# A change to a kernel

A Trainium2 kernel in Tile for eight cores. Each change is traced through the code before it is run; then its result is given, and at the end why.

## The inputs

The reference program's inputs, by name, type and shape, before any split over the cores:

~~~text
x: bfloat16 [2708, 128]
adj: bfloat16 [2708, 2708]
L0_gnn_Wq: bfloat16 [128, 128]
L0_gnn_bq: bfloat16 [128]
L0_gnn_Wk: bfloat16 [128, 128]
L0_gnn_bk: bfloat16 [128]
L0_gnn_Wv: bfloat16 [128, 128]
L0_gnn_bv: bfloat16 [128]
L0_gnn_Ws: bfloat16 [128, 128]
L0_gnn_bs: bfloat16 [128]
L0_gnn_Wb: bfloat16 [384, 1]
L1_gnn_msg_w: bfloat16 [128, 256]
L1_gnn_msg_b: bfloat16 [128]
L1_gnn_upd_w: bfloat16 [128, 256]
L1_gnn_upd_b: bfloat16 [128]
L1_gnn_ln_w: bfloat16 [128]
L1_gnn_ln_b: bfloat16 [128]
~~~

## The kernel

This version passes the check below. Parts that the changes do not touch are left out, as marked.

~~~python
import numpy as np
import ml_dtypes
from concourse import mybir
import concourse.bass as bass
N = 2708
D = 128
NP = 8
R = 113
CS = 341
NT = NP * CS
NB = 11
G = NT // NB
GP = CS // NB
TT = 13
NPS = 5
SL = TT * 128
KT = [(0, 5), (5, 9), (9, 13)]
GRP = [([0], 0, 5, 636), ([1, 2], 5, 13, 1020)]
# ... lines 19 to 21 left out
Alu = mybir.AluOpType
Act = mybir.ActivationFunctionType
AX = mybir.AxisListType
F32 = mybir.dt.float32
F16 = mybir.dt.float16
BF = mybir.dt.bfloat16
I32 = mybir.dt.int32
U32 = mybir.dt.uint32
U16 = mybir.dt.uint16
def input_shard_spec():
    return {}
def _consts():
# ... lines 34 to 45 left out
    kk = np.concatenate([np.arange(b - a) for a, b in KT])
    f32[:, 88:101] = p[:, None] + 128 * kk[None, :]
# ... lines 48 to 52 left out
def pieces(a, b):
    return [(o, min(512, b - o)) for o in range(a, b, 512)]
def kernel(tc, ins, outs):
    nc = tc.nc
    V, S, P, PE, SY = nc.vector, nc.scalar, nc.gpsimd, nc.tensor, nc.sync
# ... lines 58 to 61 left out
    with tc.sbuf_pool(name="w", bufs=1) as w, tc.sbuf_pool(name="wk", bufs=2) as wk, \
            tc.psum_pool(name="ps", bufs=1) as ps:
        def psum(tag, shape, dt=F32, bufs=1):
            return ps.tile(shape, dt, name=tag, tag=tag, bufs=bufs)
# ... lines 66 to 69 left out
        xo = w.tile([128, 3, D], BF, name="xo")
        S.dma_start(out=bc[:], in_=db[:, :])
        P.memset(xs[64:96, 2, 512:1024], 0.0)
        P.memset(xo[96:128, :, :], 0.0)
        pid = SY.partition_id()
        SY.dma_start(out=adjt[0][0:R, 0:N], in_=adj[bass.DynSlice(pid, R, 24), :])
        SY.dma_start(out=adjt[1][0:R, 0:N], in_=adj[bass.DynSlice(pid + 8, R, 24), :])
# ... lines 77 to 83 left out
        for t in range(3):
            n = R if t < 2 else 112
            SY.dma_start(out=xo[0:n, t, :], in_=x[bass.DynSlice(pid + 8 * t, n, 24), :])
        SY.dma_start(out=xo[112:113, 2, :], in_=x[bass.DynSlice(lastrow, 1), :])
        Wq = w.tile([128, 2, D], BF, name="Wqs")
        Wk = w.tile([128, D], BF, name="Wk")
        Wv = w.tile([128, D], BF, name="Wv")
        brow = w.tile([1, 5, D], BF, name="brow")
# ... lines 92 to 94 left out
        for k, nm in enumerate(["L0_gnn_bq", "L0_gnn_bs"]):
            SY.dma_start(out=brow[0:1, k, :], in_=ins[nm][:].rearrange("(o f) -> o f", o=1))
        bkc16 = w.tile([128, 1], BF, name="bkc16")
        SY.dma_start(out=bkc16[:], in_=ins["L0_gnn_bk"][:].rearrange("(f o) -> f o", o=1))
        SY.dma_start(out=Wv[:], in_=ins["L0_gnn_Wv"][:, :])
        SY.dma_start(out=brow[0:1, 2, :], in_=ins["L0_gnn_bv"][:].rearrange("(o f) -> o f", o=1))
        Wb3 = w.tile([128, 3, D], BF, name="Wb3")
        SY.dma_start(out=Wb3[:], in_=ins["L0_gnn_Wb"][:, :].rearrange("(k f) o -> (o k) f", k=3).partition_broadcast(128))
        mw = w.tile([128, 256], BF, name="mw")
        uw = w.tile([128, 256], BF, name="uw")
        SY.dma_start(out=mw[:], in_=ins["L1_gnn_msg_w"][:, :])
        SY.dma_start(out=uw[:], in_=ins["L1_gnn_upd_w"][:, :])
        for k, nm in ((3, "L1_gnn_msg_b"), (4, "L1_gnn_upd_b")):
            SY.dma_start(out=brow[0:1, k, :], in_=ins[nm][:].rearrange("(o f) -> o f", o=1))
        lnw = w.tile([128, 2, D], BF, name="lnw")
        SY.dma_start(out=lnw[:, 0, :], in_=ins["L1_gnn_ln_w"][:].partition_broadcast(128))
        SY.dma_start(out=lnw[:, 1, :], in_=ins["L1_gnn_ln_b"][:].partition_broadcast(128))
        pidc = w.tile([128, 1], F32, name="pidc")
        SY.dma_start(out=pidc[:], in_=did[bass.DynSlice(pid, 1), :].rearrange("a b -> (a b)").partition_broadcast(128))
        ident = bc[:, 0:128]
# ... lines 115 to 125 left out
        dum = w.tile([128, 512], BF, name="dum")
        V.memset(dum[:], 0.0)
        sm = ps.tile([128, 512], F32, name="sm")
        pk = ps.tile([128, 512], F32, name="pk")
        pk2 = ps.tile([128, 512], F32, name="pk2")
        pdum = psum("pf", [128, 512], F32, NPS)
        for _ in range(13):
            PE.matmul(pdum[:], dum[:, 0:128], dum[:], start=True, stop=True)
        S.preload_act_table_set("natural_log_exp_and_others")
        for t in range(3):
            V.memset(adjt[t][:, N:NT], 0.0)
        capt = w.tile([128, G], F16, name="capt")
        V.memset(capt[:], CAP - 40.0)
        magic = w.tile([128, 2], F32, name="magic")
        V.memset(magic[:, 0:1], MAGIC)
        V.memset(magic[:, 1:2], -MAGIC)
        onesb = w.tile([1, 128], BF, name="onesb")
        V.memset(onesb[:], 1.0)
        iE0 = w.tile([128, 640], F16, name="iE0")
        P.iota(iE0[:], [[1, 640]], base=0, channel_multiplier=0, allow_small_or_imprecise_dtypes=True)
        iE = w.tile([128, 640], F16, name="iE")
        V.tensor_scalar(iE[:], iE0[:], 0.5, None, Alu.add)
        xT = w.tile([128, NP, CS], BF, name="xT")
        P.memset(xT[:, :, 339:341], 0.0)
# ... lines 150 to 161 stand in the diff
        for t in range(3):
            E = (KT[t][1] - KT[t][0]) * 128
            P.memset(st[t][:, E:E + 1], 1.0)
        wsb = [w.tile([128, G + 1], F16, name=f"wsb{t}") for t in range(3)]
        R2 = [w.tile([128, G + 1], F16, name=f"R2{t}") for t in range(3)]
        for t in range(3):
            P.memset(wsb[t][:, 0:1], 0.0)
            P.memset(R2[t][:, 0:1], 0.0)
        sid = w.tile([128, NB + 1, 128], F16, name="sid")
        for b in range(NB):
            V.tensor_scalar(sid[:, b, :], ident, float(2048 + 2 ** b if b else 2048), None, Alu.mult)
        V.tensor_copy(sid[:, NB, :], ident)
        halfr = w.tile([1, 128 + G], F16, name="halfr")
# ... lines 175 to 184 stand in the diff
            pt = psum("pf", [128, 2, 512], BF, NPS)
            for q in range(2):
                for ct in range(3):
                    n = 128 if ct < 2 else 83
                    PE.transpose(pt[:, q, ct * 128:ct * 128 + n], xs[0:n, ct, (q0 + q) * 128:(q0 + q + 1) * 128],
                                 ident[0:n, 0:n])
            (S.copy if q0 < 4 else V.tensor_copy)(xT[:, q0:q0 + 2, 0:339], pt[:, :, 0:339])
        ST = w.tile([128, SL], F16, name="ST")
        Sm = w.tile([128, TT, 128], BF, name="Sm")
        idxw = w.tile([128, TT * 8], U16, name="idxw")
        Gs = w.tile([128, TT], F32, name="Gs")
        V2 = w.tile([128, TT], F32, name="V2")
        bs = w.tile([128, TT], F32, name="bs")
        ro = w.tile([128, TT, 2], F32, name="ro")
        tot = w.tile([128, 3], F16, name="tot")
        offs = w.tile([128, 3, 3], F32, name="offs")
        R1 = [w.tile([128, 512], F16, name=f"R1{t}") for t in range(3)]
        mask = [w.tile([128, NT], BF, name=f"mask{t}") for t in range(3)]
        def pkv(t):
            return pk2[:, 0:G] if t == 2 else pk[:, t * 256:t * 256 + G]
        clt = [w.tile([128, 640], F16, name=f"cl{t}") for t in range(3)]
        def masks(t):
            V.tensor_scalar(mask[t][0:R, :], adjt[t][0:R, :], 0.0, None, Alu.not_equal)
        def words(t, a=0, b=NB + 2):
            mv = mask[t][0:R, :].rearrange("p (c q) -> p q c", q=8)
            for i in range(a, b):
                if i == 0:
                    PE.matmul(pkv(t), halfr[0:1, 0:128], halfr[0:1, 128:128 + G], start=True, stop=False)
                else:
                    PE.matmul(pkv(t), sid[0:R, i - 1, :], mv[:, :, (i - 1) % NB::NB], start=False, stop=(i == NB + 1))
        def counts(t):
            mf = wk.tile([128, G], F32, name="mf")
            S.activation(mf[:], pkv(t), Act.Identity, bias=magic[:, 0:1], scale=1.0 / 2048)
            with nc.allow_low_precision(reason="counts are integers, exact up to the slot capacity"):
                S.activation(R2[t][:, 1:G + 1], mf[:], Act.Identity, bias=magic[:, 1:2], accum_out=tot[:, t:t + 1])
            P.tensor_scalar(offs[:, t, 2:3], tot[:, t:t + 1], 0.5, None, Alu.mult)
        def prefix(t):
            PE.matmul(sm[:, 2 * t:2 * t + 1], tri, tot[:, t:t + 1], start=True, stop=True)
            PE.matmul(sm[:, 2 * t + 1:2 * t + 2], tri1, tot[:, t:t + 1], start=True, stop=True)
            V.tensor_scalar(offs[:, t, 0:2], sm[:, 2 * t:2 * t + 2], CAP, -CAP, Alu.min, Alu.max)
            P.tensor_copy(R1[t][:, 0:1], offs[:, t, 0:1])
            P.tensor_copy(R3[:, t, 1:2], offs[:, t, 0:1])
        def dist(t):
            k0, k1 = KT[t]
            E = (k1 - k0) * 128
            cl = clt[t]
            S.activation(cl[:, 0:E], iE[:, 0:E], Act.Abs, bias=offs[:, t, 1:2])
        def select(t):
            k0, k1 = KT[t]
            E = (k1 - k0) * 128
            V.tensor_tensor_scan(R1[t][:, 1:G], capt[:, 0:G - 1], R2[t][:, 1:G], offs[:, t, 0:1], Alu.min, Alu.add)
            V.tensor_scalar(ST[:, k0 * 128:k1 * 128], clt[t][:, 0:E], offs[:, t, 2:3], None, Alu.is_lt)
        def starts(t):
            E = (KT[t][1] - KT[t][0]) * 128
            P.tensor_scalar(st[t][:, 0:E], iE0[:, 0:E], offs[:, t, 0:1], None, Alu.is_equal)
        def diffs(t):
            V.scalar_tensor_tensor(wsb[t][:, 1:G + 1], pkv(t), 1.0 / 2048, R2[t][:, 1:G + 1], Alu.mult, Alu.subtract)
            V.tensor_tensor(R1[t][:, G:2 * G], wsb[t][:, 1:G + 1], wsb[t][:, 0:G], Alu.subtract)
        def fetch(t, a, b):
            for k in range(a, b):
                lh = ST[:, k * 128:(k + 1) * 128]
                pf = psum("pf", [128, 512], F32, NPS)
                PE.matmul(pf[:, 0:2 * G], lh, R1[t][:, 0:2 * G], start=True, stop=False)
                PE.matmul(pf[:, G:2 * G], lh, R2[t][:, 0:G], start=False, stop=True)
                sg = wk.tile([128, G], BF, name="sg", bufs=3)
                S.activation(sg[:], pf[:, 0:G], Act.Sign, bias=ebias[:, k:k + 1], scale=-1.0,
                             accum_out=Gs[:, k:k + 1])
                jk = wk.tile([128, G], BF, name="jk")
                V.scalar_tensor_tensor(jk[:], sg[:], 1.0, pf[:, G:2 * G], Alu.add, Alu.mult,
                                       accum_out=V2[:, k:k + 1])
        def rowof(t):
            k0, k1 = KT[t]
            for k in range(k0, k1):
                PE.matmul(sm[:, 8 + 2 * k:10 + 2 * k], ST[:, k * 128:(k + 1) * 128], R3[:, t, :], start=True, stop=True)
            V.tensor_copy(ro[:, k0:k1, :], sm[:, 8 + 2 * k0:8 + 2 * k1].rearrange("p (t c) -> p t c", c=2))
        def decode(grp):
            tiles, k0, k1, gn = grp
            T = k1 - k0
            sl = slice(k0, k1)
            Vi = wk.tile([128, 8], I32, name="Vi")
            V.tensor_scalar(Vi[:, 0:T], V2[:, sl], 1024.0, 1023.5, Alu.mult, Alu.add)
            kin = wk.tile([128, 8], F32, name="kin")
            V.tensor_tensor(kin[:, 0:T], ecol[:, sl], ro[:, sl, 1], Alu.subtract)
            yield
            cx = wk.tile([128, 8], I32, name="cx")
            V.tensor_scalar(cx[:, 0:T], Vi[:, 0:T], 11, None, Alu.arith_shift_right)
            bits = wk.tile([128, 8, NB], I32, name="bits")
            V.tensor_tensor(bits[:, 0:T, :], Vi[:, 0:T].unsqueeze(2).to_broadcast([128, T, NB]),
                            shf[:, 0:T, :], Alu.logical_shift_right)
            yield
            V.tensor_scalar(bits[:, 0:T, :], bits[:, 0:T, :], 1, None, Alu.bitwise_and)
            V.tensor_tensor(kin[:, 0:T], kin[:, 0:T], cx[:, 0:T], Alu.subtract)
            yield
            cb_ = wk.tile([128, 8, NB], F32, name="cb_")
            V.tensor_tensor_scan(cb_[:, 0:T, :].rearrange("p t b -> p (t b)"), nfirst[:, 0:T * NB],
                                 bits[:, 0:T, :].rearrange("p t b -> p (t b)"), 0.0, Alu.mult, Alu.add)
            yield
            V.tensor_tensor(cb_[:, 0:T, :], cb_[:, 0:T, :], kin[:, 0:T].unsqueeze(2).to_broadcast([128, T, NB]),
                            Alu.is_le)
            yield
            V.tensor_reduce(bs[:, sl], cb_[:, 0:T, :], AX.X, Alu.add)
            yield
            jf = wk.tile([128, 8], F16, name="jf")
            V.scalar_tensor_tensor(jf[:, 0:T], Gs[:, sl], NB * 0.5, bs[:, sl], Alu.mult, Alu.add)
            yield
            rw = wk.tile([128, 8, 8], F16, name="rw")
            V.tensor_tensor(rw[:, 0:T, :], jf[:, 0:T].unsqueeze(2).to_broadcast([128, T, 8]),
                            blk.unsqueeze(1).to_broadcast([128, T, 8]), Alu.mult)
            yield
            pw = sm[:, 40 + k0 * 8:40 + k1 * 8]
            PE.matmul(pw[:, 0:T * 8], wrapm, rw[:, 0:T, :].rearrange("p t q -> p (t q)"), start=True, stop=True)
            V.tensor_scalar(idxw[:, k0 * 8:k1 * 8], pw[:, 0:T * 8], float(NB * (G - 2) // 2), float(NT - 1),
                            Alu.add, Alu.min)
        def gather(grp, table):
            tiles, k0, k1, gn = grp
            P.indirect_copy(xe[:, k0 * 128:k0 * 128 + gn, :], table[:].rearrange("p q (c o) -> p (q c) o", o=1),
                            idxw[:, k0 * 8:k1 * 8], True)
        P.tensor_copy(R3[:, :, 0], rid.to_broadcast([128, 3]))
        Qs = w.tile([128, SL], F16, name="Qs")
# ... lines 304 to 310 stand in the diff
                PE.transpose(pt[:, t * 128:(t + 1) * 128], xo[:, t, :], ident)
            S.copy(xoT[:].rearrange("p t f -> p (t f)"), pt[:, 0:384])
        def queries():
            for a, dst in ((0, qs), (1, xr)):
                pq = psum("pf", [128, 4, 128], F32, NPS)
                PE.matmul(pq[:, 0:3, :], onesb[:], brow[0:1, a:a + 1, :].to_broadcast([1, 3, D]), start=True, stop=False)
                for t in range(3):
                    PE.matmul(pq[:, t, :], xoT[:, t, :], Wq[:, a, :], start=False, stop=(t == 2))
# ... lines 319 to 328 stand in the diff
            for t in tiles:
                a, b = KT[t]
                for (o, n) in pieces(a * 128, b * 128):
                    pq = psum("pf", [128, 512], F32, NPS)
                    PE.matmul(pq[:, 0:n], qs[:, t, :], ST[:, o:o + n], start=True, stop=True)
                    S.copy(Qs[:, o:o + n], pq[:, 0:n])
        M, E = 96, 640
        brk = w.tile([M, E], F32, name="brk")
        def breaks():
            for (o, n) in pieces(0, E):
                pb = psum("pf", [128, 512], F32, NPS)
                mm = []
                for t in range(3):
                    Et = (KT[t][1] - KT[t][0]) * 128
                    f1 = min(o + n, Et)
                    if f1 > o:
                        mm.append((mkw[:, 68 - 32 * t:68 - 32 * t + M], st[t][:, o:f1], slice(0, f1 - o)))
                    r0 = max(o, E - Et)
                    lo, m = E - o - n + 1, o + n - r0
                    mm.append((mkw[:, 64 - 32 * t:64 - 32 * t + M], st[t][:, lo:lo + m][:, ::-1], slice(r0 - o, n)))
                for i, (lh, rh, sl) in enumerate(mm):
                    PE.matmul(pb[0:M, sl], lh, rh, start=(i == 0), stop=(i == len(mm) - 1))
                S.copy(brk[:, o:o + n], pb[0:M, 0:n])
        def onehot(grp):
            tiles, k0, k1, gn = grp
            for k in range(k0, k1, 4):
                m = min(4, k1 - k)
                pt = psum("pf", [128, 8, 128], F16, NPS)
                for j in range(m):
                    PE.transpose(pt[:, j, :], ST[:, (k + j) * 128:(k + j + 1) * 128], sid[:, NB, :])
                S.copy(Sm[:, k:k + m, :], pt[:, 0:m, :])
        bkc = w.tile([128, 1], F32, name="bkc")
        P.tensor_copy(bkc[:], bkc16[:])
        w13 = w.tile([128, D], F32, name="w13")
        w23 = w.tile([128, D], F32, name="w23")
# ... lines 364 to 371 stand in the diff
            V.tensor_tensor(xx[:], xo[:], xr[:], Alu.add)
        x1 = w.tile([128, 3, D], F32, name="x1")
        x1b = w.tile([128, 3, D], BF, name="x1b")
        SC = float(1.0 / np.sqrt(32.0))
        mv0 = w.tile([128, 3, 2], F32, name="mv0")
        rs0 = w.tile([128, 3], F32, name="rs0")
        xeT = xe[:].rearrange("p e o -> p (e o)")
        pr = w.tile([128, SL], BF, name="pr")
        fb = w.tile([M, E], F32, name="fb")
# ... lines 381 to 388 stand in the diff
            for (o, n) in pieces(grp[1] * 128, grp[2] * 128):
                pkk = psum("pf", [128, 512], F32, NPS)
                PE.matmul(pkk[:, 0:n], Wk[:], xeT[:, o:o + n], start=True, stop=True)
                V.scalar_tensor_tensor(pr[:, o:o + n], pkk[:, 0:n], bkc[:], Qs[:, o:o + n], Alu.add, Alu.mult)
        def values(k0, k1):
            for k in range(k0, k1, 4):
                m = min(4, k1 - k)
                pvp = psum("pf", [128, 512], F32, NPS)
                for j in range(m):
                    PE.matmul(pvp[:, j * 128:(j + 1) * 128].rearrange("p (c h) -> p c h", h=4), onesb[:], bvT,
                              start=(j == 0), stop=False)
# ... lines 400 to 406 stand in the diff
                pl = psum("pf", [128, 512], F32, NPS)
                mm = []
                for t in range(3):
                    s0, Et = KT[t][0] * 128, (KT[t][1] - KT[t][0]) * 128
                    f1 = min(o + n, Et)
                    if f1 > o:
                        mm.append((bow[:, 68 - 32 * t:68 - 32 * t + M], pr[:, s0 + o:s0 + f1], slice(0, f1 - o)))
                    r0 = max(o, E - Et)
                    lo, m = E - o - n, o + n - r0
                    mm.append((bow[:, 64 - 32 * t:64 - 32 * t + M], pr[:, s0 + lo:s0 + lo + m][:, ::-1], slice(r0 - o, n)))
# ... lines 417 to 436 stand in the diff
            for t in range(3):
# ... lines 438 to 469 stand in the diff
            st6 = w.tile([128, 3, 6], F32, name="st6")
            for t in range(3):
                V.scalar_tensor_tensor(y[:, t, :], y[:, t, :], z[:, t:t + 1], xx[:, t, :], Alu.mult, Alu.add)
            for t in range(3):
                V.bn_stats(st6[:, t, :], y[:, t, :])
            for t in range(3):
                V.bn_aggr(mv0[:, t, :], st6[:, t, :])
            S.activation(rs0[:], mv0[:, :, 1], Act.Ln, bias=epsc[:])
            S.activation(rs0[:], rs0[:], Act.Exp, scale=-0.5)
            for t in range(3):
# ... lines 480 to 488 stand in the diff
        def edgepos():
            gi = w.tile([128, TT], I32, name="gi")
            V.tensor_scalar(gi[:], Gs[:], 0.5, float(G // 2 - 1), Alu.mult, Alu.add)
            pj = w.tile([128, TT], I32, name="pj")
            V.tensor_scalar(pj[:], gi[:], 1058.0, None, Alu.mult)
            yield
            V.tensor_scalar(pj[:], pj[:], 15, None, Alu.arith_shift_right)
            cj = w.tile([128, TT], F32, name="cj")
            V.scalar_tensor_tensor(cj[:], pj[:], -float(GP), gi[:], Alu.mult, Alu.add)
            yield
            V.scalar_tensor_tensor(cj[:], cj[:], float(NB), bs[:], Alu.mult, Alu.add)
            V.scalar_tensor_tensor(cj[:], cj[:], 8.0, pj[:], Alu.mult, Alu.add)
            yield
            V.tensor_scalar(cj[:], cj[:], float(N - 1), None, Alu.min)
            ir = w.tile([128, TT], F32, name="ir")
            V.tensor_scalar(ir[:], ro[:, :, 0], 24.0, pidc[:], Alu.mult, Alu.add)
            yield
            for t in range(3):
                a, b = KT[t]
                V.tensor_scalar(ir[:, a:b], ir[:, a:b], float(8 * t - 24), 0.0, Alu.add, Alu.max)
            V.tensor_scalar(ir[:], ir[:], float(N - 1), None, Alu.min)
            yield
            V.scalar_tensor_tensor(fi[:], ir[:], float(N), cj[:], Alu.mult, Alu.add)
        ae = w.tile([128, TT], BF, name="ae")
        def indirect():
            for k in range(TT):
                P.indirect_dma_start(out=ae[:, k:k + 1], out_offset=None,
                                     in_=adj[:, :].rearrange("a b -> (a b)").rearrange("(a o) -> a o", o=1),
                                     in_offset=bass.IndirectOffsetOnAxis(ap=fi[:, k:k + 1], axis=0))
        Sa = w.tile([128, TT, 128], BF, name="Sa")
        aef = w.tile([128, TT], F32, name="aef")
        def wsum():
            for (_, k0, k1, gn) in GRP:
# ... lines 522 to 538 stand in the diff
                PE.matmul(pmb[:, t * 128:(t + 1) * 128], onesb[:], brow[0:1, 3, :], start=False, stop=True)
            S.copy(ss[:].rearrange("p t f -> p (t f)"), pmb[:, 0:384])
# ... lines 541 to 599 stand in the diff
            nt = t1 - t0
            with tc.collective(replica_groups=[list(range(8))], shared_outs=[ev[:, t0:t1]], sems=1) as cc:
                (recv,) = cc.sems
                cc.remote_dma_broadcast_einops(ev[:, t0:t1], yo[0:R, t0:t1], remote_sem=recv, repeat="R p t f -> S p t R f")
                cc.wait_inc(recv, 16, acquire=[ev[:, t0:t1]])
            SY.dma_start(out=out[0:2688, :].rearrange("(r t q) c -> r t (q c)", t=3, q=8)[:, t0:t1, :],
                         in_=ev[0:112, t0:t1].rearrange("p t q f -> p t (q f)"))
            a = 2688 + 8 * t0
            n = min(2688 + 8 * t1, N) - a
            SY.dma_start(out=out[a:a + n, :].rearrange("(o a) c -> o (a c)", o=1),
                         in_=ev[112:113, t0:t1].rearrange("p t q f -> p (t q f)")[:, 0:n * D])
        ET = mybir.EngineType
        with tc.manual_schedule(engines={ET.PE, ET.DVE, ET.Activation, ET.Pool}):
            masks(0)
            words(0)
            counts(0)
            masks(1)
            words(1, 0, 7)
            prefix(0)
            words(1, 7)
            dist(0)
            masks(2)
            counts(1)
            diffs(0)
            select(0)
# ... lines 625 to 639 left out
            fetch(0, 3, 4)
            select(2)
            fetch(0, 4, 5)
            rowof(0)
            for q0 in range(0, NP, 2):
                table(q0)
            dA = decode(GRP[0])
            next(dA)
            for k in range(5, 9):
                fetch(1, k, k + 1)
                next(dA)
            rowof(1)
            for k in range(9, 12):
                fetch(2, k, k + 1)
                next(dA)
            for _ in dA:
                pass
            gather(GRP[0], xT)
            fetch(2, 12, 13)
            rowof(2)
            own()
            queries()
            qedge(GRP[0])
            warm(2)
# ... lines 664 to 704 stand in the diff
~~~

## The check

Each version is built for the chip and then run in the instruction-level simulator with its race detector on. The run must end, and the outputs must be finite and agree with the reference within bounds. A version can fail by a data race, a semaphore race, a deadlock, NaN or inf, wrong values, a read of memory that it has not written, or a refusal by the build. The simulator fills memory that was never written with NaN and refuses most reads of bytes that still belong to an earlier tile. Tile gives a tile its slot at its first write; tiles of one tag take their slots in the order in which the code first writes them, while other ready work may be reordered; a deadlock over slots is found when the kernel is built.

## Change 1, to the kernel above

~~~diff
--- before.py
+++ after.py
@@ -150,12 +150,12 @@
         xe = w.tile([128, SL, 1], BF, name="xe")
         for (_, k0, k1, gn) in GRP:
             P.memset(xe[:, k0 * 128 + gn:k1 * 128, :], 0.0)
-        mhalf = w.tile([128, 2], F32, name="mhalf")
+        mhalf = w.tile([128, 3], F32, name="mhalf")
         P.memset(mhalf[:], -0.5)
         epsc = w.tile([128, 1], F32, name="epsc")
         P.memset(epsc[:], 1e-5)
-        x1oT = w.tile([128, CS], BF, name="x1oT")
-        P.memset(x1oT[:, 339:341], 0.0)
+        x1oT = w.tile([64, CS, 2], BF, name="x1oT")
+        P.memset(x1oT[:, 339:341, :], 0.0)
         x1c = w.tile([128, 3, 128], BF, name="x1c")
         P.memset(x1c[:, :, R:128], 0.0)
         st = [w.tile([128, 648], BF, name=f"st{t}") for t in range(3)]
@@ -175,10 +175,13 @@
         P.memset(halfr[0:1, 0:128], -1023.5)
         P.memset(halfr[0:1, 128:128 + G], 1.0)
         R3 = w.tile([128, 3, 2], F16, name="R3")
+        idx2 = w.tile([128, 57], U16, name="idx2")
+        V.memset(idx2[:], 0.0)
         idf = w.tile([128, 96], F32, name="idf")
         V.tensor_copy(idf[:], ident[:, 0:96])
-        def warm(n):
-            pd = psum("pf", [128, 512], F32, NPS)
+        def warm(n, pd=None):
+            if pd is None:
+                pd = psum("pf", [128, 512], F32, NPS)
             for _ in range(n):
                 PE.matmul(pd[:], dum[:, 0:128], dum[:], start=True, stop=True)
         def table(q0):
@@ -304,7 +307,7 @@
         xoT = w.tile([128, 3, 128], BF, name="xoT")
         qs = w.tile([128, 3, D], F16, name="qs")
         xr = w.tile([128, 3, D], F32, name="xr")
-        wT = w.tile([128, 4, D], BF, name="wT")
+        wT = w.tile([128, 5, D], BF, name="wT")
         def own():
             pt = psum("pf", [128, 1024], BF, NPS)
             for t in range(3):
@@ -319,10 +322,11 @@
                 S.copy(dst[:], pq[:, 0:3, :])
         def weights():
             pt = psum("pf", [128, 1024], BF, NPS)
-            for k in range(4):
-                src = (mw if k < 2 else uw)[:, (k % 2) * 128:(k % 2) * 128 + 128]
-                PE.transpose(pt[:, k * 128:(k + 1) * 128], src, ident)
-            S.copy(wT[:].rearrange("p t f -> p (t f)"), pt[:, 0:512])
+            for i, src in enumerate((mw[:, 0:128], uw[:, 0:128], uw[:, 128:256])):
+                PE.transpose(pt[:, i * 128:(i + 1) * 128], src, ident)
+            for f in range(2):
+                PE.transpose(pt[:, (3 + f) * 128:(4 + f) * 128], mwd[:, f, :], ident)
+            S.copy(wT[:].rearrange("p t f -> p (t f)"), pt[:, 0:640])
         Qs = w.tile([128, SL], F16, name="Qs")
         def qedge(grp):
             tiles, k0, k1, gn = grp
@@ -364,8 +368,24 @@
         zx = w.tile([128, 3], F32, name="zx")
         xx = w.tile([128, 3, D], F32, name="xx")
         P.tensor_tensor(w13[:], Wb3[:, 0, :], Wb3[:, 2, :], Alu.add)
+        wvm = w.tile([128, 2, D], F32, name="wvm")
+        wvz = w.tile([128, 4], BF, name="wvz")
+        bvz = w.tile([1, 4], BF, name="bvz")
+        w13h = w13[:].rearrange("p (c h) -> p h c", h=4)
+        P.tensor_tensor(wvm[:, 0, :].rearrange("p (h c) -> p h c", h=4), Wv[:].rearrange("p (h c) -> p h c", h=4),
+                        w13h, Alu.mult)
+        P.tensor_tensor(wvm[0:1, 1, :].rearrange("p (h c) -> p h c", h=4),
+                        brow[0:1, 2, :].rearrange("p (h c) -> p h c", h=4), w13h[0:1], Alu.mult)
         P.tensor_tensor(w23[:], Wb3[:, 1, :], Wb3[:, 2, :], Alu.subtract)
         jk2 = w.tile([128, 3, D], F32, name="jk2")
+        mwd = w.tile([128, 2, 128], BF, name="mwd")
+        for f in range(2):
+            P.tensor_copy(mwd[:, f, :].rearrange("p (r c) -> p r c", r=2),
+                          mw[:, 128 + 64 * f:192 + 64 * f].unsqueeze(1).to_broadcast([128, 2, 64]))
+        def vz():
+            with nc.allow_low_precision(reason="bf16 weights of the gate"):
+                V.tensor_reduce(wvz[:], wvm[:, 0, :].rearrange("p (h c) -> p h c", h=4), AX.X, Alu.add)
+                V.tensor_reduce(bvz[:], wvm[0:1, 1, :].rearrange("p (h c) -> p h c", h=4), AX.X, Alu.add)
         def xrdot():
             for t in range(3):
                 V.scalar_tensor_tensor(jk2[:, t, :], xr[:, t, :], 1.0, w23[:], Alu.mult, Alu.mult, accum_out=zx[:, t:t + 1])
@@ -381,8 +401,8 @@
         fr = w.tile([M, E], F32, name="fr")
         ls = w.tile([128, TT, 4], F32, name="ls")
         d1 = w.tile([128, TT, 4], F32, name="d1")
-        Vs = w.tile([128, TT, 128], BF, name="Vs")
-        pv = w.tile([128, TT, 132], BF, name="pv")
+        Vs = w.tile([128, TT, 132], BF, name="Vs")
+        pv = w.tile([128, TT, 136], BF, name="pv")
         WvT = Wv[:].rearrange("f (h c) -> f c h", h=4)
         bvT = brow[0:1, 2, :].rearrange("o (h c) -> o c h", h=4)
         def product(grp):
@@ -400,7 +420,14 @@
                 for j in range(m):
                     PE.matmul(pvp[:, j * 128:(j + 1) * 128].rearrange("p (c h) -> p c h", h=4),
                               xeT[:, (k + j) * 128:(k + j + 1) * 128], WvT, start=False, stop=(j == m - 1))
-                S.copy(Vs[:, k:k + m, :], pvp[:, 0:m * 128].rearrange("p (k f) -> p k f", f=128))
+                S.copy(Vs[:, k:k + m, 0:128], pvp[:, 0:m * 128].rearrange("p (k f) -> p k f", f=128))
+        def gates():
+            zc = sm[:, 224:224 + 4 * TT]
+            PE.matmul(zc.rearrange("p (k h) -> p k h", h=4), onesb[:], bvz[:].unsqueeze(1).to_broadcast([1, TT, 4]),
+                      start=True, stop=False)
+            for k in range(TT):
+                PE.matmul(zc[:, 4 * k:4 * k + 4], xeT[:, k * 128:(k + 1) * 128], wvz[:], start=False, stop=(k == TT - 1))
+            S.copy(Vs[:, :, 128:132], zc.rearrange("p (k h) -> p k h", h=4))
         def logits():
             prev = BIG
             for (o, n) in pieces(0, E):
@@ -417,20 +444,19 @@
                 for i, (lh, rh, sl) in enumerate(mm):
                     PE.matmul(pl[0:M, sl], lh, rh, start=(i == 0), stop=(i == len(mm) - 1))
                 V.tensor_tensor_scan(fb[:, o:o + n], brk[:, o:o + n], pl[0:M, 0:n], prev, Alu.add, Alu.max)
+                S.copy(fr[:, E - o - n:E - o], fb[:, o:o + n][:, ::-1])
                 prev = fb[:, o + n - 1:o + n]
             for k in range(TT):
                 PE.matmul(sm[:, 160 + 4 * k:164 + 4 * k], pr[:, k * 128:(k + 1) * 128], bow[:, 68:72], start=True, stop=True)
             S.copy(ls[:], sm[:, 160:160 + 4 * TT].rearrange("p (t h) -> p t h", h=4))
         def maxima():
-            S.copy(fr[:], fb[:, ::-1])
             pmf = psum("pf", [128, 512], F32, NPS)
             pmr = psum("pf", [128, 512], F32, NPS)
             vf = pmf[:, 0:5 * M].rearrange("p (k c) -> p k c", c=M)
             vr = pmr[:, 0:5 * M].rearrange("p (k c) -> p k c", c=M)
             for k in range(5):
                 PE.transpose(vf[:, k, :], fb[:, k * 128:(k + 1) * 128], idf[0:M, 0:M])
-            for k in range(5):
-                PE.transpose(vr[:, k, :], fr[:, k * 128:(k + 1) * 128], idf[0:M, 0:M])
+                PE.transpose(vr[:, 4 - k, :], fr[:, (4 - k) * 128:(5 - k) * 128], idf[0:M, 0:M])
             for t in range(3):
                 a, b = KT[t]
                 V.tensor_tensor(d1[:, a:b, :], ls[:, a:b, :], vf[:, 0:b - a, 32 * t:32 * t + 4], Alu.subtract)
@@ -438,32 +464,32 @@
                 a, b = KT[t]
                 V.tensor_tensor(ls[:, a:b, :], ls[:, a:b, :], vr[:, 0:b - a, 32 * t + 4:32 * t + 8], Alu.subtract)
             V.tensor_tensor(d1[:], d1[:], ls[:], Alu.min)
-            S.activation(pv[:, :, 128:132], d1[:], Act.Exp, scale=SC)
+            S.activation(pv[:, :, 132:136], d1[:], Act.Exp, scale=SC)
         def attend():
             for t in range(3):
                 a, b = KT[t]
-                V.tensor_tensor(pv[:, a:b, 0:128].rearrange("p k (c h) -> p k c h", h=4),
+                V.tensor_tensor(pv[:, a:b, 0:132].rearrange("p k (c h) -> p k c h", h=4),
                                 Vs[:, a:b, :].rearrange("p k (c h) -> p k c h", h=4),
-                                pv[:, a:b, 128:132].unsqueeze(2).to_broadcast([128, b - a, 32, 4]), Alu.mult)
+                                pv[:, a:b, 132:136].unsqueeze(2).to_broadcast([128, b - a, 33, 4]), Alu.mult)
                 for k in range(a, b):
-                    PE.matmul(pk[:, t * 132:t * 132 + 132], Sm[:, k, :], pv[:, k, :], start=(k == a), stop=(k == b - 1))
+                    PE.matmul(pk[:, t * 136:t * 136 + 136], Sm[:, k, :], pv[:, k, :], start=(k == a), stop=(k == b - 1))
         def update0():
-            pav = pk[:, 0:396].rearrange("p (t f) -> p t f", f=132)
+            pav = pk[:, 0:408].rearrange("p (t f) -> p t f", f=136)
             den = w.tile([128, 3, 4], F32, name="den")
-            V.tensor_scalar(den[:], pav[:, :, 128:132], 1e-30, None, Alu.max)
+            V.tensor_scalar(den[:], pav[:, :, 132:136], 1e-30, None, Alu.max)
             V.reciprocal(den[:], den[:])
             ob = w.tile([128, 3, D], F32, name="ob")
-            V.tensor_tensor(ob[:].rearrange("p t (c h) -> p t c h", h=4),
-                            pav[:, :, 0:128].rearrange("p t (c h) -> p t c h", h=4),
-                            den[:].unsqueeze(2).to_broadcast([128, 3, 32, 4]), Alu.mult)
+            zz = w.tile([128, 3, 4], F32, name="zz")
+            V.tensor_tensor(zz[:], pav[:, :, 128:132], den[:], Alu.mult)
             z = w.tile([128, 3], F32, name="z")
-            jk = w.tile([128, 3, D], F32, name="jk3")
-            for t in range(3):
-                V.scalar_tensor_tensor(jk[:, t, :], ob[:, t, :], 1.0, w13[:], Alu.mult, Alu.mult, accum_out=z[:, t:t + 1])
+            V.tensor_reduce(z[:], zz[:], AX.X, Alu.add)
             V.tensor_tensor(z[:], z[:], zx[:], Alu.add)
             V.tensor_scalar(z[:], z[:], 80.0, None, Alu.min)
             S.activation(z[:], z[:], Act.Exp)
             y = w.tile([128, 3, D], F32, name="y")
+            V.tensor_tensor(ob[:].rearrange("p t (c h) -> p t c h", h=4),
+                            pav[:, :, 0:128].rearrange("p t (c h) -> p t c h", h=4),
+                            den[:].unsqueeze(2).to_broadcast([128, 3, 32, 4]), Alu.mult)
             V.tensor_tensor(y[:], ob[:], xr[:], Alu.subtract)
             V.tensor_scalar(z[:], z[:], 1.0, None, Alu.add)
             V.reciprocal(z[:], z[:])
@@ -480,9 +506,11 @@
                 V.tensor_scalar(x1b[:, t, :], y[:, t, :], mv0[:, t, 0:1], rs0[:, t:t + 1], Alu.subtract, Alu.mult)
             pt = psum("pf", [128, 1024], BF, NPS)
             for t in range(3):
-                PE.transpose(pt[:, t * 128:(t + 1) * 128], x1b[:, t, :], ident)
-            S.copy(x1oT[:, 0:339].rearrange("p (r t) -> p t r", t=3),
-                   pt[:, 0:384].rearrange("p (t r) -> p t r", r=128)[:, :, 0:R])
+                for f in range(2):
+                    PE.transpose(pt[0:64, (3 * f + t) * 128:(3 * f + t + 1) * 128], x1b[:, t, f * 64:f * 64 + 64], ident)
+            for f in range(2):
+                (S.copy, V.tensor_copy)[f](x1oT[:, 0:339, f].rearrange("p (r t) -> p t r", t=3),
+                       pt[0:64, f * 384:f * 384 + 384].rearrange("p (t r) -> p t r", r=128)[:, :, 0:R])
             for t in range(3):
                 V.tensor_scalar(x1[:, t, :], y[:, t, :], mv0[:, t, 0:1], rs0[:, t:t + 1], Alu.subtract, Alu.mult)
         fi = w.tile([128, TT], U32, name="fi")
@@ -522,17 +550,31 @@
                 V.tensor_copy(aef[:, k0:k1], ae[:, k0:k1])
                 for k in range(k0, k1):
                     V.tensor_scalar(Sa[:, k, :], Sm[:, k, :], aef[:, k:k + 1], None, Alu.mult)
-        x1T = w.tile([128, NP, CS], BF, name="x1T")
+        x1T = w.tile([128, NP, CS * 2], BF, name="x1T")
         def exchange():
-            with tc.collective(replica_groups=[list(range(8))], shared_outs=[x1T[:]], sems=1) as cc:
+            with tc.collective(replica_groups=[list(range(8))], shared_outs=[x1T[0:64]], sems=1) as cc:
                 (recv,) = cc.sems
-                cc.remote_dma_broadcast_einops(x1T[:], x1oT[:], remote_sem=recv, repeat="R p f -> S p R f")
-                cc.wait_inc(recv, 16, acquire=[x1T[:]])
+                cc.remote_dma_broadcast_einops(x1T[0:64], x1oT[:].rearrange("p c f -> p (c f)"), remote_sem=recv,
+                                               repeat="R p f -> S p R f")
+                cc.wait_inc(recv, 16, acquire=[x1T[0:64]])
+        xg = w.tile([128, 899, 1], U32, name="xg")
+        def lists():
+            V.tensor_copy(idx2[0:64, 0:56], idxw[0:64, 0:56])
+            V.tensor_copy(idx2[64:128, 0:48], idxw[64:128, 56:104])
+        def doubled():
+            V.tensor_copy(x1T[64:128, 0:6, :], x1T[0:64, 0:6, :])
+            S.copy(x1T[64:128, 6:8, :], x1T[0:64, 6:8, :])
+        def regather():
+            P.indirect_copy(xg[:], x1T[:].rearrange("p q c -> p (q c)").bitcast(U32).rearrange("p (c o) -> p c o", o=1),
+                            idx2[:], True)
         ss = w.tile([128, 3, D], F16, name="ss")
         yo = w.tile([128, 3, D], BF, name="yo")
         x1p = w.tile([128, 3, D], F32, name="x1p")
         def own1():
-            V.tensor_copy(x1c[:, :, 0:R], x1oT[:, 0:339].rearrange("p (r t) -> p t r", t=3))
+            pt = psum("pf", [128, 1024], BF, NPS)
+            for t in range(3):
+                PE.transpose(pt[:, t * 128:(t + 1) * 128], x1b[:, t, :], ident)
+            S.copy(x1c[:, :, 0:R], pt[:, 0:384].rearrange("p (t r) -> p t r", r=128)[:, :, 0:R])
             pmb = psum("pf", [128, 512], F32, NPS)
             for t in range(3):
                 PE.matmul(pmb[:, t * 128:(t + 1) * 128], x1c[:, t, :], wT[:, 0, :], start=True, stop=False)
@@ -541,59 +583,68 @@
             V.tensor_tensor(x1p[:], x1[:], lnw[:, 1:2, :].to_broadcast([128, 3, D]), Alu.add)
         mv1 = w.tile([128, 3, 2, 2], F32, name="mv1")
         rs1 = w.tile([128, 3, 2], F32, name="rs1")
-        def norm(h, nt, ts, c):
-            for i in range(nt):
-                st6 = wk.tile([128, 6], F32, name="st61")
-                V.bn_stats(st6[:], h[:, i, :])
-                V.bn_aggr(mv1[:, ts.start + i, c, :], st6[:])
-            tmp = wk.tile([128, 2], F32, name="ve")
-            V.tensor_scalar(tmp[:, 0:nt], mv1[:, ts, c, 1], 1e-5, None, Alu.add)
-            P.tensor_tensor(rs1[:, ts, c], tmp[:, 0:nt], mhalf[:, 0:nt], Alu.pow)
-        def layer1(grp):
-            tiles, k0, k1, gn = grp
-            nt, T = len(tiles), k1 - k0
-            s0, s1 = k0 * 128, k1 * 128
-            ts = slice(tiles[0], tiles[0] + nt)
-            g = wk.tile([128, 8, D], BF, name="g")
-            parts = [(t, o, n) for t in tiles for (o, n) in pieces(KT[t][0] * 128, KT[t][1] * 128)]
+        g = w.tile([128, TT, D], BF, name="g")
+        h = w.tile([128, 3, D], F32, name="h")
+        agt = w.tile([128, 3, D], BF, name="agt")
+        banks = [(0, 4), (7, 11), (4, 7), (11, 13)]
+        tile_of = [t for t in range(3) for _ in range(*KT[t])]
+        def norm(tiles, c):
+            st6 = wk.tile([128, 3, 6], F32, name="st61")
+            ts = slice(tiles[0], tiles[-1] + 1)
+            for t in tiles:
+                V.bn_stats(st6[:, t, :], h[:, t, :])
+            for t in tiles:
+                V.bn_aggr(mv1[:, t, c, :], st6[:, t, :])
+            V.tensor_scalar(rs1[:, ts, c], mv1[:, ts, c, 1], 1e-5, None, Alu.add)
+            P.tensor_tensor(rs1[:, ts, c], rs1[:, ts, c], mhalf[:, ts], Alu.pow)
+        def sender():
             phs = []
-            for (t, o, n) in parts:
+            for (a, b) in banks:
                 ph = psum("pf", [128, 512], F32, NPS)
                 phs.append(ph)
-                for j, k in enumerate(range(o // 128, (o + n) // 128)):
-                    PE.matmul(ph[:, j * 128:j * 128 + 128], ST[:, k * 128:(k + 1) * 128], ss[:, t, :],
-                              start=(j == 0), stop=False)
-            yield
-            for (t, o, n), ph in zip(parts, phs):
-                for j, k in enumerate(range(o // 128, (o + n) // 128)):
-                    PE.matmul(ph[:, j * 128:j * 128 + 128], xeT[:, k * 128:(k + 1) * 128], wT[:, 1, :],
-                              start=False, stop=(j == n // 128 - 1))
-                S.activation(g[:].rearrange("p t f -> p (t f)")[:, o - s0:o - s0 + n], ph[:, 0:n], Act.Gelu)
-            h = wk.tile([128, 2, D], F32, name="h")
+                for k in range(a, b):
+                    PE.matmul(ph[:, (k - a) * 128:(k - a + 1) * 128], ST[:, k * 128:(k + 1) * 128], ss[:, tile_of[k], :],
+                              start=(k == a), stop=False)
             pu = psum("pf", [128, 512], F32, NPS)
-            PE.matmul(pu[:, 0:nt * 128].rearrange("p (t f) -> p t f", f=128), onesb[:],
-                      brow[0:1, 4:5, :].to_broadcast([1, nt, D]), start=True, stop=False)
-            for i, t in enumerate(tiles):
-                PE.matmul(pu[:, i * 128:(i + 1) * 128], x1c[:, t, :], wT[:, 2, :], start=False, stop=False)
-            for i, t in enumerate(tiles):
+            PE.matmul(pu[:, 0:384].rearrange("p (t f) -> p t f", f=128), onesb[:],
+                      brow[0:1, 4:5, :].to_broadcast([1, 3, D]), start=True, stop=False)
+            for t in range(3):
+                PE.matmul(pu[:, t * 128:(t + 1) * 128], x1c[:, t, :], wT[:, 1, :], start=False, stop=False)
+            return phs, pu
+        def messages(phs):
+            xgv = xg[:].rearrange("p e o -> p (e o)").bitcast(BF).rearrange("p (e f) -> p e f", f=2)
+            for half in range(2):
+                todo = []
+                for (a, b), ph in list(zip(banks, phs))[2 * half:2 * half + 2]:
+                    q, d = (slice(0, 64), 0) if a < 7 else (slice(64, 128), 7)
+                    todo.append([(ph[:, (k - a) * 128:(k - a + 1) * 128], xgv[q, (k - d) * 128:(k - d + 1) * 128, f],
+                                  wT[q, 3 + f, :], f == 1 and k == b - 1) for k in range(a, b) for f in range(2)])
+                for i in range(max(map(len, todo))):
+                    for lst in todo:
+                        if i < len(lst):
+                            o, l, r, stop = lst[i]
+                            PE.matmul(o, l, r, start=False, stop=stop)
+                for (a, b), ph in list(zip(banks, phs))[2 * half:2 * half + 2]:
+                    S.activation(g[:, a:b, :], ph[:, 0:(b - a) * 128].rearrange("p (k f) -> p k f", f=128), Act.Gelu)
+        def aggregate(tiles, pu):
+            for t in tiles:
                 a, b = KT[t]
-                pg = psum("pf", [128, 512], F32, NPS)
                 for k in range(a, b):
-                    PE.matmul(pg[:, 0:128], g[:, k - k0, :], Sa[:, k, :], start=(k == a), stop=(k == b - 1))
-                ag = wk.tile([128, 128], BF, name="ag")
-                V.tensor_copy(ag[:], pg[:, 0:128])
-                PE.matmul(pu[:, i * 128:(i + 1) * 128], ag[:], wT[:, 3, :], start=False, stop=(i == nt - 1))
-            S.activation(h[:, 0:nt, :], pu[:, 0:nt * 128].rearrange("p (t f) -> p t f", f=128), Act.Gelu)
-            yield
-            V.tensor_tensor(h[:, 0:nt, :], h[:, 0:nt, :], x1[:, ts, :], Alu.add)
-            norm(h, nt, ts, 0)
-            for i, t in enumerate(tiles):
-                V.scalar_tensor_tensor(h[:, i, :], h[:, i, :], mv1[:, t, 0, 0:1], lnw[:, 0, :], Alu.subtract, Alu.mult)
-            for i, t in enumerate(tiles):
-                V.scalar_tensor_tensor(h[:, i, :], h[:, i, :], rs1[:, t, 0:1], x1p[:, t, :], Alu.mult, Alu.add)
-            norm(h, nt, ts, 1)
-            for i, t in enumerate(tiles):
-                V.tensor_scalar(yo[:, t, :], h[:, i, :], mv1[:, t, 1, 0:1], rs1[:, t, 1:2], Alu.subtract, Alu.mult)
+                    PE.matmul(pk2[:, t * 128:t * 128 + 128], g[:, k, :], Sa[:, k, :], start=(k == a), stop=(k == b - 1))
+                V.tensor_copy(agt[:, t, :], pk2[:, t * 128:t * 128 + 128])
+                PE.matmul(pu[:, t * 128:(t + 1) * 128], agt[:, t, :], wT[:, 2, :], start=False, stop=(t == 2))
+        def tail(tiles, pu):
+            ts = slice(tiles[0], tiles[-1] + 1)
+            S.activation(h[:, ts, :], pu[:, tiles[0] * 128:tiles[-1] * 128 + 128].rearrange("p (t f) -> p t f", f=128), Act.Gelu)
+            V.tensor_tensor(h[:, ts, :], h[:, ts, :], x1[:, ts, :], Alu.add)
+            norm(tiles, 0)
+            for t in tiles:
+                V.scalar_tensor_tensor(h[:, t, :], h[:, t, :], mv1[:, t, 0, 0:1], lnw[:, 0, :], Alu.subtract, Alu.mult)
+            for t in tiles:
+                V.scalar_tensor_tensor(h[:, t, :], h[:, t, :], rs1[:, t, 0:1], x1p[:, t, :], Alu.mult, Alu.add)
+            norm(tiles, 1)
+            for t in tiles:
+                V.tensor_scalar(yo[:, t, :], h[:, t, :], mv1[:, t, 1, 0:1], rs1[:, t, 1:2], Alu.subtract, Alu.mult)
         ev = w.tile([R, 3, NP, D], BF, name="ev")
         def finish(grp):
             t0, t1 = grp[0][0], grp[0][-1] + 1
@@ -664,41 +715,37 @@
             for _ in decode(GRP[1]):
                 pass
             gather(GRP[1], xT)
+            product(GRP[0])
             ep = edgepos()
-            breaks()
-            onehot(GRP[0])
-            product(GRP[0])
             for _ in ep:
                 pass
             indirect()
+            vz()
+            xrdot()
+            breaks()
+            onehot(GRP[0])
             qedge(GRP[1])
             values(0, 5)
             onehot(GRP[1])
-            xrdot()
             product(GRP[1])
             logits()
+            gates()
             values(5, 13)
             warm(3)
             maxima()
             weights()
             warm(2)
+            lists()
             attend()
             update0()
+            exchange()
             own1()
-            exchange()
             wsum()
-            mA = layer1(GRP[0])
-            mB = layer1(GRP[1])
-            gather(GRP[1], x1T)
-            gather(GRP[0], x1T)
-            next(mB)
-            next(mA)
-            next(mB)
-            warm(4)
-            next(mA)
-            for _ in mB:
-                pass
-            finish(GRP[1])
-            for _ in mA:
-                pass
-            finish(GRP[0])
+            phs, pu = sender()
+            doubled()
+            regather()
+            warm(8, pk)
+            messages(phs)
+            aggregate([0, 1, 2], pu)
+            tail([0, 1, 2], pu)
+            finish(([0, 1, 2], 0, 0, 0))
~~~

### Trace

1. Hunks in order.
   - `mhalf` becomes 3 wide. `x1oT` becomes [64, 341, 2].
   - New `idx2` [128, 57] U16. `warm` accepts a given bank.
   - `wT` gets 5 blocks, the last two from `mwd`.
   - New `wvm`, `wvz`, `bvz`, `mwd`, `vz`.
   - `Vs` is 132 wide, `pv` 136. `gates` uses `sm[:, 224:276]`.
   - `fr` is filled piecewise in `logits`; `maxima` transposes in a new order.
   - `attend` and `update0` use a 136 stride in `pk`; the gate comes from `zz`.
   - `x1T` is [128, 8, 682]; `exchange` fills partitions 0 to 63; new `lists`, `doubled`, `regather`, `xg`.
   - `own1` transposes `x1b` again. `layer1` becomes `sender`, `messages`, `aggregate`, `tail`, with `pk2` and five `pf` tiles. One `finish` covers three tiles. The call order changes.

2. Gate algebra. The old z was the sum of `ob` times `w13`, with `ob` laid out as c*4+h from `WvT` (`"f (h c) -> f c h"`). The new `wvm[p, h, c]` is Wv[h*32+c] times `w13h`, which is w13[c*4+h]. Does the permutation match? Flat slot c*4+h of `ob` holds Wv column h*32+c, so the products are the same. Reduced over c, `wvz` is [128, 4], and `bvz` is formed alike on partition 0. In `attend`, column 128+h of `Vs` is multiplied by weight h (33 groups of 4). `zz` divides by `den`, and the sum over h is the old z. The added rounding is bf16 on a logit that was already made from bf16 `pv` products; no gross change follows.

3. `gates` in PSUM. Its 52 columns are 224 to 275. Printed users of `sm` are 0 to 33, 40 to 143 and 160 to 211, so columns are disjoint. Its `start=True` clears the has_written bits of the whole bank; does an open group suffer? The others in `sm` are single start-and-stop matmuls, all complete in PE order before it. The first matmul covers all 52 columns, then 13 accumulate 4 columns each. `S.copy(ls...)` and the next PE write are on one tensor, whose same-bank accesses Tile orders. `bvz` and `wvz` come from `vz()`, called earlier, under `allow_low_precision`.

4. `fr`. Pieces are (0, 512) and (512, 128). The first writes `fr[:, 128:640]` from fb 511 down to 0; the second `fr[:, 0:128]` from fb 639 down to 512. Thus fr[j] = fb[639-j], the former whole reversal. `vr` is filled at 4, 3, 2, 1, 0, so all five blocks exist before they are read; `vr` and `vf` are separate tiles.

5. `pk` strides: 3*136 = 408 fp32, inside 512. Each tile's group ends before the next `start`. `pav[:, :, 132:136]` reads the weight sums and 128:132 the gates, both written by the 136-column matmul.

6. `x1oT`. Six transposes of [128, 64] fill `pt[0:64, 0:768]` of 1024 BF columns. Block 3f+t holds features 64f to 64f+63 of tile t, and the copy reads `f * 384 : f * 384 + 384`. ACT and DVE read one bank: can they collide? The PSUM page of the Trainium skill says that two reads by different engines also collide, but both are accesses to one tile, which Tile serialises by bank. Columns 339 and 340 are zeroed for both f. All of `x1oT` is written before sending.

7. Exchange. Source is [64, 682], destination `x1T[0:64]` [64, 8, 682]. Does halving the partitions alter the count of 16? `finish` waits for 16 with 113 partitions and the old exchange did with 128, so that count did not follow the partition count in two printed uses. `doubled` then writes partitions 64 to 127, ranks 0 to 5 on DVE and 6 to 7 on ACT. They start at 0 and 64 and span 64 partitions. The whole table is written before `regather`.

8. `regather`. The table in U32 is 8*682/2 = 2728 entries, and `idxw` is capped at `NT - 1` = 2727. Indices: 57 columns times 16 is 912, at least the 899 wanted. Partitions 0 to 63 take idxw 0:56 (tiles 0 to 6, 896 slots); 64 to 127 take 56:104 (tiles 7 to 12, 768 slots). The remainder is zero from `V.memset(idx2[:], 0.0)`. Slots formerly skipped (the last four of each group) are now gathered: is the index in range? A slot whose `ST` column is zero has zero `pf`; its sign follows `ebias`, whose definition is left out. If that is positive Gs is 248, giving 1364+1353+bs, clamped to 2727. Such a column also transposes to a zero row of `Sm`, so its message has no weight.

9. Views. `xgv[q, ..., f]` is a [64, 128] operand of step 2. `wT[q, 3 + f, :]` row r*64+c holds `mw` column 128+64f+c for both r, matching feature 64f+c on partition c or 64+c. `wT` renumbering: 0 is message part one (`own1`), 1 and 2 the update parts (`sender`, `aggregate`). All agree.

10. Row tiles. Banks (0,4), (4,7) use rows 0 to 63; (7,11), (11,13) rows 64 to 127 with d = 7. Do different row tiles meet in one bank? In `messages`, half 0 alternates (0,4) with (7,11), half 1 (4,7) with (11,13). Each bank sees one 64-row tile only, after the full-array writes of `sender`, and the tensor engine page states that matmuls start and complete in program order. First trip: k=0, f=0 and k=7, f=0. Middle: k=2, f=0 and k=9, f=0. Half 1's last trip is only k=6, f=1, with stop; lists of 6 and 4 are handled by `if i < len(lst)`.

11. Slots of `pf`. Three banks are `sm`, `pk`, `pk2`, five are `pf`. `sender` takes four plus `pu`, exactly five, all live until the Gelus and `tail`. Does anything ask for a sixth meanwhile? `warm(8, pk)` writes `pk`, whose last readers are in `update0`; `aggregate` uses `pk2`; `doubled` and `regather` use none. No cycle arises. Earlier `own1` tiles have their readers before `sender`.

12. Engine orders. `product(GRP[0])` now precedes `edgepos`; its Qs came from `qedge(GRP[0])`, its xe from the first gather. `xrdot` needs xr from `queries`. `wsum` on DVE needs `indirect`, issued earlier on Pool. `exchange` needs only `x1oT`. Every wait points backward in program order.

13. Tail. `rs1`, `mv1`, `h`, `agt` are fully written for three tiles before use; `mhalf[:, 0:3]` fits. `aggregate` uses 384 columns of `pk2`, group by group. `finish`: t0=0, t1=3, a=2688, n=2708-2688=20, from a row of 24. Covered. SBUF growth, mainly `x1T` +5456 bytes and `xg` 3596, is small.

14. No step ends in a fault. The riskiest new access is the U32 gather with duplicated halves; `lists`, `doubled` and the memset of `idx2` close its inputs, and `warm(8, pk)` avoids the sixth slot. Residual doubt lies in builder rules for a 64-partition collective and a 4-byte gather. The forecast is a pass.

Verdict before the run: it passes the check (chance of passing: 77 in 100).

### Result

The version passed the check.

## Why change 1 passed

A near version deadlocked:

~~~text
concourse.bass_interp.DeadlockException: Deadlock detected!
Tile pf_952 (needed by I-953, InstMatmult from kernel.py::185) is waiting for a slot of tag 'pf' (without tag= or offset=, a tile's tag is its name) of pool 'ps' (bufs=5); all of that tag's slots are held by pf_927, pf_932, pf_934, pf_939, pf_944.
If the tiles on a line above must be live at the same time, raise bufs= for their tag or give some of them another tag.
Core 0, ins I-954, InstMatmult from kernel.py::185 deadlocked waiting for instruction I-953, InstMatmult from kernel.py::185 to start in instruction I-954
[cut]
~~~

From that version to this one (the hunks that bear on the fault; 3 others are left out):

~~~diff
--- before.py
+++ after.py
@@ -180,6 +180,7 @@
         idf = w.tile([128, 96], F32, name="idf")
         V.tensor_copy(idf[:], ident[:, 0:96])
-        def warm(n):
-            pd = psum("pf", [128, 512], F32, NPS)
+        def warm(n, pd=None):
+            if pd is None:
+                pd = psum("pf", [128, 512], F32, NPS)
             for _ in range(n):
                 PE.matmul(pd[:], dum[:, 0:128], dum[:], start=True, stop=True)
@@ -737,5 +745,5 @@
             doubled()
             regather()
-            warm(8)
+            warm(8, pk)
             messages(phs)
             aggregate([0, 1, 2], pu)
~~~

The easiest place to break was the `pf` ring. `sender` takes one tile for each of the four entries of `banks` and a fifth for `pu`. All five keep their slots until `messages` and `tail` read them, and `NPS = 5`. The next matmuls in the order are the filler, so they may not ask for a `pf` tile.

`warm(8, pk)` meets that: with `pd` given, the branch `if pd is None:` is skipped and the dummies write the permanent tile `pk`. Its last printed readers are the `pav` reads in `update0`, earlier in the order, and aggregation goes to `pk2`.

The near version called `warm(8)` there. Its message names pf_952 waiting while pf_927, pf_932, pf_934, pf_939 and pf_944 hold all five slots. The readers that would free them come after the filler in the scheduled order, so the build found a cycle. The pf_952 request is this filler call: the first hunk starts at line 180 of the near version, so `kernel.py::185` is the `PE.matmul` in `warm`, and `warm(8)` is the call of `warm` that comes while the five tiles of `sender` are live. The deciding rule, one slot per live tile of a tag, comes from the message.

A second risk, two row tiles writing one bank, is avoided because each entry of `banks` lies wholly below or wholly from `k = 7`. The PSUM page of the Trainium skill states that rule; no chip run is shown.

The trace in hindsight. The forecast was right. Step 11 decided it: four tiles plus `pu` are exactly five, and `warm(8, pk)` asks for no sixth. The near version's message confirms that count. Step 10 closed the row-tile risk by keeping each bank to one half of the rows.



Step 8 rested on `ebias`, which is left out, and followed only its positive branch. Step 7 inferred the count of 16 from two printed uses; the tools settle it as 2 from each of eight senders. The result settles the doubts of step 14 about the 64-partition collective and the 4-byte gather for the build and the simulator; on a chip they are not run.

To carry over. When a restructuring keeps all slots of a PSUM tag live across a wait, count every request for that tag up to the first release, warm-up filler included. Filler sent to a permanent bank is safe for the results only if the data that it overwrites there has already been read.
